# A change to a kernel

A Trainium2 kernel in raw Bass. Each change is traced through the code before it is run; then its result is given, and at the end why.

## The inputs

From the reference program:

~~~python
kernel_name = 'mk_adj_resnorm_d1_adj_r2_5a28fe'
_drawn_inputs = setup_inputs
def setup_inputs(seed: int=0):
    np.random.seed(seed)
    _w = jnp.asarray
    def _rec_inputs():
        import jax
        import jax.numpy as jnp
        _gk = jax.random.key(seed)
        x = 7.22e-05 + 1 * jax.random.normal(jax.random.fold_in(_gk, 1), (128, 128, 512), jnp.float32)
        _a = jax.random.bernoulli(jax.random.fold_in(_gk, 2), 0.125, (128, 128, 128))
        _a = jnp.logical_or(_a, jnp.swapaxes(_a, -1, -2))
        _a = jnp.logical_or(_a, jnp.eye(128, dtype=bool))
        _af = _a.astype(jnp.float32)
        _af = _af * jax.random.uniform(jax.random.fold_in(_gk, 3), (128, 128, 128), jnp.float32, 0.05, 4.42607)
        adj = _af
        return (x, adj)
    x, adj = _rec_inputs()
    def _L0_gnn_setup():
        import jax, jax.numpy as jnp
        import numpy as np
        NUM_HEADS = 16
        key = jax.random.key(seed)
        ks = jax.random.split(key, 7)
        B, N, D = (16, 256, 512)
        return {'x': jax.random.normal(ks[0], (B, N, D), dtype=jnp.float32), 'spatial_encoding': jax.random.normal(ks[1], (B, N, N), dtype=jnp.float32), 'edge_encoding': jax.random.normal(ks[2], (B, N, N), dtype=jnp.float32), 'Wq': jax.random.normal(ks[3], (D, D), dtype=jnp.float32) * D ** (-0.5), 'Wk': jax.random.normal(ks[4], (D, D), dtype=jnp.float32) * D ** (-0.5), 'Wv': jax.random.normal(ks[5], (D, D), dtype=jnp.float32) * D ** (-0.5), 'Wo': jax.random.normal(ks[6], (D, D), dtype=jnp.float32) * D ** (-0.5)}
    _L0_gnn_all = _L0_gnn_setup()
    _L0_gnn_in = {k: v for k, v in _L0_gnn_all.items() if k in ('Wq', 'Wk', 'Wv', 'Wo')}
    del _L0_gnn_all
    return {'x': x, 'adj': adj, 'L0_gnn_Wq': _L0_gnn_in['Wq'], 'L0_gnn_Wk': _L0_gnn_in['Wk'], 'L0_gnn_Wv': _L0_gnn_in['Wv'], 'L0_gnn_Wo': _L0_gnn_in['Wo']}
def setup_inputs(seed=0):
    import zlib
    import numpy as np
    out = dict(_drawn_inputs(seed))
    spreads = {}
    factors = {}
    for name, (base, spread) in spreads.items():
        noise = np.random.default_rng([zlib.crc32(name.encode()), seed]).standard_normal(out[name].shape)
        drawn = base * np.exp(spread * noise) if base else spread * noise
        out[name] = jnp.asarray(drawn.astype(out[name].dtype))
    for name, factor in factors.items():
        out[name] = (out[name] * factor).astype(out[name].dtype)
    return out
~~~

## The kernel

This version passes the check below. Parts that the changes do not touch are left out, as marked.

~~~python
from contextlib import ExitStack
import concourse.bass as bass
from concourse import mybir
F32 = mybir.dt.float32
F32R = mybir.dt.float32r
U8 = mybir.dt.uint8
I32 = mybir.dt.int32
ALU = mybir.AluOpType
ACT = mybir.ActivationFunctionType
AX = mybir.AxisListType
P = 128
GRAPHS = 128
NODES = 128
D = 512
HEADS = 16
HD = D // HEADS
CH = D // P
TILES = CH
TH = HEADS // TILES
GG = 4
GROUPS = GRAPHS // GG
PHASES = GROUPS * TILES
PAIR = 2
BANKS = 3
BLOCK = 32
BLOCKS = NODES // BLOCK
SCALE = float(D) ** -0.5
EPS = 1e-5
BIG = 3.0e38
INF = float("inf")
ORDER = "kqvo"
WEIGHT = {"q": 0, "k": 1, "v": 2, "o": 3}
PLAN = [[("k", 1, 0), ("q", 1, 0), ("v", 3, 0), ("o", 3, -2)],
# ... lines 34 to 36 left out
FIRST_PLAN = [[("q", 1, 0), ("v", 0, 0), ("v", 1, 0), ("v", 2, 0)],
# ... lines 38 to 40 left out
LAST_PLAN = [PLAN[0],
# ... lines 42 to 44 left out
BEFORE = [("k", 0, 0), ("q", 0, 0), ("k", 1, 0)]
O_LAG = GG + 1
LAST = PHASES - 1
AFTER = [("o", 0, -1), ("o", 1, -1), ("o", 2, -1), ("o", 3, -1)]
def slots(f):
    g, t = f // TILES, f % TILES
    if f < 0:
        plan, g = BEFORE, 0
    elif f == PHASES:
        plan = AFTER
    elif g == GROUPS - 1:
        plan = LAST_PLAN[t]
    else:
        plan = PLAN[t] if g else FIRST_PLAN[t]
    return [(kind, g + ahead, index) for kind, index, ahead in plan if g + ahead >= 0]
def count(kind, g, index):
    return GG * g + index + 1
def bank_uses():
    uses = [use for f in range(-1, PHASES) for use in slots(f)]
    return uses + [use for use in slots(PHASES) if use[2] != 1]
USES = bank_uses()
USE = {use: u for u, use in enumerate(USES)}
def o_slot(g, tile):
    return tile + TILES * (g % PAIR)
def window_chunk(f):
    g, t = f // TILES, f % TILES
    chunk = {3: (g + 2, 1), 0: (g + 1, 2), 1: (g + 1, 3)}.get(t)
    return chunk if chunk and 2 <= chunk[0] < GROUPS else None
def late_chunk(f):
    g, t = f // TILES, f % TILES
    return (g + 2, 0) if t == 2 and g + 2 < GROUPS else None
def loaded_chunk(f):
    g, t = f // TILES, f % TILES
    chunk = {1: (g + 2, 0), 2: (g + 2, 1), 3: (g + 2, 2), 0: (g + 1, 3)}[t]
    return chunk if 2 <= chunk[0] < GROUPS else None
def build(nc, xt_d, x_d, adj_d, wq_d, wk_d, wv_d, wo_d, out_d, blocks_d):
    ctx = ExitStack()
    with ctx:
        def sb(name, shape, dt=F32):
            return ctx.enter_context(nc.sbuf_tensor(name, shape, dt))
        def bank(name):
            return ctx.enter_context(nc.psum_tensor(name, [P, 512], F32))
        def sem(name):
            return ctx.enter_context(nc.semaphore(name))
# ... lines 89 to 98 left out
        neg_a = sb("neg_a", [P, GG, TH, NODES])
        e_sb = sb("e_sb", [P, GG, TH, NODES])
        e_b = sb("e_b", [P, GG * TH * NODES])
        e_t = sb("e_t", [P, GG * TH * NODES])
        o_hi = sb("o_hi", [P, PAIR * TILES, 512], F32R)
        o_lo = sb("o_lo", [P, PAIR * TILES, 512], F32R)
        ident = sb("ident", [P, P])
        constants = sb("constants", [P, 5])
        ones, eps, minus_half, one_and_half, minus_one = (constants[:, c:c + 1] for c in range(5))
        neg_max = sb("neg_max", [P, GG, TH])
        is_zero = sb("is_zero", [P, 2 * TH * NODES // 4], I32)
        folded_once = sb("folded_once", [P, 2 * TH, 16], I32)
        folded_twice = sb("folded_twice", [P, 2 * TH, 8], I32)
        folded = sb("folded", [P, 2, 2 * TH, 4], I32)
        all_zero = sb("all_zero", [P, 2, 2 * TH])
        sums = sb("sums", [P, GG, TH])
        recip = sb("recip", [P, GG, TH])
        nonzero = sb("nonzero", [P, GG, TH])
# ... lines 117 to 133 left out
        ps_o = bank("ps_o")
        consts = sem("consts")
        CONSTS = 11
# ... lines 137 to 142 left out
        x_loaded = [sem(f"x_loaded{i}") for i in range(GG)]
# ... lines 144 to 149 left out
        made = {kind: sem(f"{kind}_made") for kind in "qkvo"}
        v_copied = sem("v_copied")
        q_copied = sem("q_copied")
        k_copied = sem("k_copied")
        scores_done = sem("scores_done")
        biased = sem("biased")
        zero_step = sem("zero_step")
        folded_done = sem("folded_done")
        min_done = sem("min_done")
        exp_done = sem("exp_done")
        transposed = sem("transposed")
        saved = [sem(f"saved{half}") for half in range(2)]
        moved = sem("moved")
# ... lines 163 to 165 left out
        nonzero_done = sem("nonzero_done")
        recip_done = sem("recip_done")
        r_done = sem("r_done")
        normalised = sem("normalised")
        o_hi_done = sem("o_hi_done")
        o_lo_done = sem("o_lo_done")
        added = sem("added")
        stats_done = sem("stats_done")
# ... lines 174 to 181 left out
        xt_stage |= {(1, c): e_t[:, 512 * c:512 * (c + 1)] for c in range(CH)}
        def x_row(g, i):
            return v_sb[:, 1 - g % PAIR, i, :] if g == GROUPS - 1 else x_sb[:, i, :]
        def product_bank(kind, g, index):
            return ps_s[0] if (kind, g, index) == ("o", GROUPS - 1, 1) else ps_w[USE[kind, g, index] % BANKS]
        def turned_bank(i):
            return ps_s[(1, 2, 3, 1)[i]]
        def last_values_bank(half):
            return ps_s[2] if half else ps_o
        block = ctx.enter_context(nc.Block())
        @block.sync
        def _(sp):
            def stage_w(kind, c):
                sp.dma_start(w_stage[kind][:, c], {"q": wq_d, "v": wv_d, "o": wo_d}[kind][:, c]
                             ).then_inc(w_loaded[kind, c], 16)
            def stage_chunk(g, c):
                sp.dma_start(xt_stage[g, c], xt_d[g, c]).then_inc(xt_staged[g, c], 16)
            def load_chunk(chunk):
                if chunk is None:
                    return
                g, c = chunk
                if g > 2 or c >= 2:
                    before = CH * g + c - 2
                    sp.wait_ge(xt_hi_done, before + 1)
                    sp.wait_ge(xt_lo_done, before + 1 - CH)
                sp.dma_start(xt_raw[:, c % 2, :], xt_d[g, c]).then_inc(xt_loaded[c % 2], 16)
            def store(n):
                g, i = n // GG, n % GG
                if n >= 0:
                    sp.wait_ge(normed, n + 1)
                    sp.dma_start(out_d[g, :, i, :], x_row(g, i)).then_inc(stored[i], 16)
            def load_x(n):
                g, i = n // GG, n % GG
                if n < 0 or g == GROUPS - 1:
                    return
                if n == 0:
                    sp.wait_ge(w_hi_done, 4 * CH)
                    sp.wait_ge(wo_lo_done, CH)
                if g:
                    sp.wait_ge(stored[i], 16 * g)
                sp.dma_start(x_sb[:, i, :], x_d[g, :, i, :]).then_inc(x_loaded[i], 16)
            def save_blocks(f, half):
                sp.wait_ge(transposed, 2 * f + half + 1)
                sp.dma_start(blocks_d[f % 2, :, :, half], blocks_half[:, half]
                             ).then_inc(saved[half], 16)
# ... lines 227 to 249 left out
            for f in range(PHASES):
                g, t = f // TILES, f % TILES
                if f:
                    save_blocks(f - 1, 1)
                store(f - O_LAG - 2)
                load_x(f - GG)
                load_chunk(loaded_chunk(f))
                if t == 0 and g + 1 < GROUPS:
                    if g:
                        sp.wait_ge(biased, GG * f)
                    sp.dma_start(adj_sb[:, (g + 1) % PAIR], adj_d[g + 1]).then_inc(adj_loaded[(g + 1) % PAIR], 16)
                if f:
                    move_blocks(f - 1)
                if f == LAST - 1:
                    sp.wait_ge(values_done, GG * (GROUPS - 1))
                    sp.dma_start(v_sb[:, 1 - (GROUPS - 1) % PAIR], x_d[GROUPS - 1]).then_inc(last_x_loaded, 16)
                if f < LAST:
                    save_blocks(f, 0)
            for n in range(LAST - O_LAG - 1, GRAPHS):
                store(n)
            for i in range(GG):
                sp.wait_ge(stored[i], 16 * GROUPS)
        @block.gpsimd
        def _(pool):
# ... lines 274 to 284 left out
            pool.wait_ge(consts, CONSTS)
            def rest(out, whole, hi):
                return pool.tensor_tensor(out, whole, hi.bitcast(F32), ALU.subtract)
            def zeros(f, half):
                n = 2 * f + half
                rows = neg_a[:, 2 * half:2 * half + 2].rearrange("p i h n -> p (i h n)")
                pool.wait_ge(biased, GG * f + 2 * half + 2)
                if n:
                    pool.wait_ge(folded_done, n)
                pool.tensor_scalar(is_zero[:, :].bitcast(U8), rows, 0.0, None, ALU.is_equal).then_inc(zero_step, 1)
                words = is_zero[:, :].rearrange("p (r c) -> p r c", r=2 * TH)
                pool.wait_ge(zero_step, 3 * n + 1)
                pool.tensor_tensor(folded_once[:, :, :], words[:, :, 0:16], words[:, :, 16:32], ALU.add).then_inc(zero_step, 1)
                pool.wait_ge(zero_step, 3 * n + 2)
                pool.tensor_tensor(folded_twice[:, :, :], folded_once[:, :, 0:8], folded_once[:, :, 8:16],
                                   ALU.add).then_inc(zero_step, 1)
                if f:
                    pool.wait_ge(min_done, n - 1)
                pool.wait_ge(zero_step, 3 * n + 3)
                pool.tensor_tensor(folded[:, half], folded_twice[:, :, 0:4], folded_twice[:, :, 4:8],
                                   ALU.add).then_inc(folded_done, 1)
            def chunk_lo(chunk):
                if chunk:
                    g, c = chunk
                    pool.wait_ge(xt_hi_done, CH * g + c + 1)
                    rest(xt_lo[:, g % PAIR, c, :], xt_raw[:, c % 2, :], xt_hi[:, g % PAIR, c, :]).then_inc(xt_lo_done, 1)
            def ln(f, s):
                todo = slots(f)
                if not -len(todo) <= s < len(todo) or todo[s][0] != "o":
                    return
                _, g, i = todo[s]
                n = count("o", g, i)
                ve, minus_mean, y, vy, vyy, half, left = (ln_tmp[:, c:c + 1] for c in range(7))
                def own(c):
                    pool.wait_ge(pool_step, 8 * (n - 1) + c)
                if n > 1:
                    pool.wait_ge(rstd_done, n - 1)
                pool.wait_ge(mean_done, n)
                pool.tensor_tensor(ve, mean_var[:, i, 1:2], eps, ALU.add).then_inc(pool_step, 1)
                pool.tensor_tensor(minus_mean, mean_var[:, i, 0:1], minus_one, ALU.mult).then_inc(pool_step, 1)
                own(1)
                pool.tensor_tensor(y, ve, minus_half, ALU.pow).then_inc(pool_step, 1)
                own(3)
                pool.tensor_tensor(vy, ve, y, ALU.mult).then_inc(pool_step, 1)
                own(4)
                pool.tensor_tensor(vyy, vy, y, ALU.mult).then_inc(pool_step, 1)
                own(5)
                pool.tensor_tensor(half, vyy, minus_half, ALU.mult).then_inc(pool_step, 1)
                own(6)
                pool.tensor_tensor(left, half, one_and_half, ALU.add).then_inc(pool_step, 1)
                own(7)
                pool.tensor_tensor(rstd[:, i:i + 1], y, left, ALU.mult).then_inc(pool_step, 1)
                own(8)
                pool.tensor_tensor(shift[:, i:i + 1], minus_mean, rstd[:, i:i + 1], ALU.mult).then_inc(rstd_done, 1)
            def ln_two(g, half, call):
# ... lines 340 to 346 left out
                def own(c):
                    pool.wait_ge(pool_step, 8 * call + c)
                pool.wait_ge(rstd_done, n)
                pool.wait_ge(mean_done, n + 2)
                pool.tensor_tensor(ve, moments[:, :, 1], eps, ALU.add).then_inc(pool_step, 1)
                pool.tensor_tensor(minus_mean, moments[:, :, 0], minus_one, ALU.mult).then_inc(pool_step, 1)
                own(1)
                pool.tensor_tensor(y, ve, minus_half, ALU.pow).then_inc(pool_step, 1)
                own(3)
                pool.tensor_tensor(vy, ve, y, ALU.mult).then_inc(pool_step, 1)
                own(4)
                pool.tensor_tensor(vyy, vy, y, ALU.mult).then_inc(pool_step, 1)
                own(5)
                pool.tensor_tensor(half_vyy, vyy, minus_half, ALU.mult).then_inc(pool_step, 1)
                own(6)
                pool.tensor_tensor(left, half_vyy, one_and_half, ALU.add).then_inc(pool_step, 1)
                own(7)
                pool.tensor_tensor(to_rstd[:, two], y, left, ALU.mult).then_inc(pool_step, 1)
                own(8)
                pool.tensor_tensor(to_shift[:, two], minus_mean, to_rstd[:, two], ALU.mult).then_inc(rstd_done, 2)
            for c in range(CH):
                pool.wait_ge(xt_hi_done, CH + c + 1)
                rest(xt_lo[:, 1, c, :], xt_stage[1, c], xt_hi[:, 1, c, :]).then_inc(xt_lo_done, 1)
            for c in range(CH):
                pool.wait_ge(w_hi_done, 3 * CH + c + 1)
                rest(w_lo[:, WEIGHT["o"], c, :], w_stage["o"][:, c], w_hi[:, WEIGHT["o"], c, :]).then_inc(wo_lo_done, 1)
            for f in range(PHASES):
                chunk_lo(window_chunk(f))
                zeros(f, 0)
                zeros(f, 1)
                if f:
                    ln(f - 1, -1)
                chunk_lo(late_chunk(f))
# ... lines 380 to 383 left out
        def _(pe):
            def split_product(out, chunks, lhs_hi, lhs_lo, rhs_hi, rhs_lo, before=None, early=None):
                if before and early:
                    for c in range(chunks):
# ... lines 388 to 401 left out
            def wait_bank(u):
                if u >= BANKS:
                    kind, g, index = USES[u - BANKS]
                    free = {"k": k_copied, "q": q_copied, "v": v_copied, "o": added}[kind]
                    pe.wait_ge(free, count(kind, g, index))
            def weight_product(kind, g, index, before=None, early=None):
                u = USE[kind, g, index]
                wait_bank(u)
                out = product_bank(kind, g, index)[:, :]
                par = g % PAIR
                w, cols = WEIGHT[kind], slice(index * P, (index + 1) * P)
                if kind in "qk":
                    last = split_product(out, CH, lambda c: w_hi[:, w, c, cols], lambda c: w_lo[:, w, c, cols],
                                         lambda c: xt_hi[:, par, c, :], lambda c: xt_lo[:, par, c, :], before, early)
                elif kind == "v":
                    last = split_product(out, CH, lambda c: xt_hi[:, par, c, cols], lambda c: xt_lo[:, par, c, cols],
                                         lambda c: w_hi[:, w, c, :], lambda c: w_lo[:, w, c, :], before)
                else:
                    last = split_product(out, CH, lambda c: o_hi[:, o_slot(g, c), cols],
                                         lambda c: o_lo[:, o_slot(g, c), cols],
                                         lambda c: w_hi[:, w, c, :], lambda c: w_lo[:, w, c, :], before)
                last.then_inc(made[kind], 1)
            def first_product(kind, index):
                def early(c):
                    pe.wait_ge(xt_hi_done, c + 1)
                    pe.wait_ge(w_hi_done, c + 1)
                def before(c):
                    if kind == "k":
                        pe.wait_ge(xt0_lo_done, c + 1)
                    n = CH * ORDER.index(kind) + c + 1
                    pe.wait_ge(w_hi_done, n)
                    pe.wait_ge(w_lo_done, n)
                weight_product(kind, 0, index, before if index == 0 else None, early if kind == "k" else None)
            def turn(i):
                pe.wait_ge(biased, GG * PHASES)
                if i == GG - 1:
                    pe.wait_ge(turned_copied, 1)
                pe.wait_ge(normalised, 2 * LAST + i // 2 + 1)
                for h in range(TH):
                    last = pe.transpose(turned_bank(i)[:, h * P:(h + 1) * P], e_sb[:, i, h, :], ident[:, :])
                last.then_inc(turned, 1)
            def scores(f):
                pe.wait_ge(k_copied, f + 1)
                pe.wait_ge(q_copied, f + 1)
                if f:
                    pe.wait_ge(biased, GG * f)
                slot = f % TILES % 2
                for i in range(GG):
# ... lines 450 to 455 left out
            def values(f, quads, out):
                g, t = f // TILES, f % TILES
                if t == 0:
                    pe.wait_ge(v_copied, GG * (g + 1))
                if f:
                    pe.wait_ge(o_lo_done, f)
                if f < LAST:
                    pe.wait_ge(moved, 16 * BLOCKS * (f + 1))
                for i in quads:
                    if f == LAST:
                        pe.wait_ge(turned_copied, i + 1)
                    for h in range(TH):
                        cols = slice((TH * t + h) * HD, (TH * t + h + 1) * HD)
                        weights = t_plain[:, i, h, :] if f == LAST else t_blocks[:, :, i // 2, i % 2, h, :]
                        last = pe.matmul(out[HD * h:HD * (h + 1), i * P:(i + 1) * P],
                                         v_sb[:, g % PAIR, i, cols], weights, start=True, stop=True)
                last.then_inc(values_done, 1)
            def output(g, index):
                if index == 0:
                    if g == 0:
                        pe.wait_ge(w_hi_done, 4 * CH)
                        pe.wait_ge(wo_lo_done, CH)
                    pe.wait_ge(o_lo_done, TILES * (g + 1))
                weight_product("o", g, index)
            def last_output(index, tiles):
                g = GROUPS - 1
                w, cols, out = WEIGHT["o"], slice(index * P, (index + 1) * P), product_bank("o", g, index)[:, :]
                for c in tiles:
                    hi, lo = o_hi[:, o_slot(g, c), cols], o_lo[:, o_slot(g, c), cols]
                    pe.matmul(out, lo, w_hi[:, w, c, :], start=(c == 0), stop=False)
                    pe.matmul(out, hi, w_lo[:, w, c, :], start=False, stop=False)
                    last = pe.matmul(out, hi, w_hi[:, w, c, :], start=False, stop=(c == TILES - 1))
                return last
# ... lines 489 to 512 left out
            older, third, late = range(TILES - 2), (TILES - 2,), (TILES - 1,)
            pe.wait_ge(o_lo_done, LAST - 1)
            wait_bank(USE["o", GROUPS - 1, 0])
            last_output(0, older)
            pe.wait_ge(biased, GG * PHASES)
            last_output(1, older)
            wait_bank(USE["o", GROUPS - 1, 2])
# ... lines 520 to 522 left out
            turn(1)
            wait_bank(USE["o", GROUPS - 1, 3])
            last_output(3, older)
            pe.wait_ge(o_lo_done, LAST)
            last_output(0, third)
            last_output(1, third)
            values(LAST, (0, 1), last_values_bank(0))
            turn(2)
            turn(3)
            last_output(2, third)
            last_output(3, third)
            pe.wait_ge(o_lo_done, PHASES)
            last_output(0, late).then_inc(made["o"], 1)
            last_output(1, late).then_inc(made["o"], 1)
            values(LAST, (2, 3), last_values_bank(1))
            pe.wait_ge(o_lo_done, PHASES + 1)
            last_output(2, late).then_inc(made["o"], 1)
            last_output(3, late).then_inc(made["o"], 1)
        @block.scalar
        def _(act):
            def copy(out, in_, scale=1.0):
                return act.activation(out, in_, ACT.Copy, scale=scale)
            def take(f, s):
                todo = slots(f)
                if not -len(todo) <= s < len(todo) or todo[s][0] == "o":
                    return
                kind, g, index = todo[s]
                in_ = ps_w[USE[kind, g, index] % BANKS][:, :]
                act.wait_ge(made[kind], count(kind, g, index))
                if kind == "v":
                    copy(v_sb[:, g % PAIR, index, :], in_).then_inc(v_copied, 1)
                elif kind == "q":
                    copy(q_sb[:, index % 2, :], in_, SCALE).then_inc(q_copied, 1)
                else:
                    copy(k_sb[:, index % 2, :], in_).then_inc(k_copied, 1)
            def weight_hi(kind):
                for c in range(CH):
                    act.wait_ge(w_loaded[kind, c], 16)
                    copy(w_hi[:, WEIGHT[kind], c, :], w_stage[kind][:, c]).then_inc(w_hi_done, 1)
            def staged_hi(g, c):
                act.wait_ge(xt_staged[g, c], 16)
                copy(xt_hi[:, g, c, :], xt_stage[g, c]).then_inc(xt_hi_done, 1)
            def chunk_hi(chunk):
                if chunk:
                    g, c = chunk
                    if c == 0:
                        act.wait_ge(made["q"], TILES * (g - 1))
                    act.wait_ge(xt_loaded[c % 2], 16 * (2 * (g - 2) + c // 2 + 1))
                    copy(xt_hi[:, g % PAIR, c, :], xt_raw[:, c % 2, :]).then_inc(xt_hi_done, 1)
            def normalise(f, s):
                todo = slots(f)
                if -len(todo) <= s < len(todo) and todo[s][0] == "o":
                    _, g, i = todo[s]
                    n = count("o", g, i)
                    if f == LAST:
                        n = GG * (GROUPS - 1)
                    act.wait_ge(rstd_done, n)
                    row = x_row(g, i)
                    act.activation(row, row, ACT.Identity, scale=rstd[:, i:i + 1],
                                   bias=shift[:, i:i + 1]).then_inc(normed, 1)
            def normalise_last(i):
                act.wait_ge(rstd_done, GG * (GROUPS - 1) + 2 * (i // 2) + 2)
                row = x_row(GROUPS - 1, i)
                act.activation(row, row, ACT.Identity, scale=last_rstd[:, i:i + 1],
                               bias=last_shift[:, i:i + 1]).then_inc(normed, 1)
            def exps(f, i):
                if f and i % 2 == 0:
                    act.wait_ge(transposed, 2 * (f - 1) + i // 2 + 1)
                act.wait_ge(biased, count("t", f, i))
                for h in range(TH):
                    last = act.activation(e_sb[:, i, h, :], neg_a[:, i, h, :], ACT.Exp, scale=-1.0,
                                          bias=neg_max[:, i, h:h + 1], accum_out=sums[:, i, h:h + 1])
                last.then_inc(exp_done, 1)
            def turned_out(i):
                act.wait_ge(values_done, LAST)
                act.wait_ge(turned, i + 1)
                copy(t_plain[:, i].rearrange("p a b -> p (a b)"), turned_bank(i)[:, :]).then_inc(turned_copied, 1)
            def values_hi(f):
                g, t = f // TILES, f % TILES
                if g > 1:
                    act.wait_ge(made["o"], GG * (g - 1))
                act.wait_ge(values_done, f + 1)
                copy(o_hi[:, o_slot(g, t), :], ps_o[:, :]).then_inc(o_hi_done, 1)
            def values_hi_half(half):
                cols = slice(2 * P * half, 2 * P * (half + 1))
                bank = last_values_bank(half)
                act.wait_ge(made["o"], GG * (GROUPS - 2))
                act.wait_ge(values_done, PHASES + half)
                copy(o_hi[:, o_slot(GROUPS - 1, TILES - 1), cols], bank[:, cols]).then_inc(o_hi_done, 1)
            for c in range(CH):
                act.dma_start(w_stage["k"][:, c], wk_d[:, c]).then_inc(w_loaded["k", c], 16)
            for c in range(CH):
                staged_hi(0, c)
                act.wait_ge(w_loaded["k", c], 16)
                copy(w_hi[:, WEIGHT["k"], c, :], w_stage["k"][:, c]).then_inc(w_hi_done, 1)
            weight_hi("q")
            take(-1, 0)
# ... lines 620 to 622 left out
                staged_hi(1, c)
            take(-1, 2)
            for f in range(PHASES):
                if f > 1:
                    values_hi(f - 2)
                chunk_hi(window_chunk(f))
                if f == 0:
                    act.wait_ge(w_lo_done, 2 * CH)
                for i in range(GG):
                    exps(f, i)
                    if i % 2:
                        take(f, i // 2)
                if f == 0:
                    weight_hi("o")
                else:
                    normalise(f - 1, -1)
                chunk_hi(late_chunk(f))
                for s in range(2, len(slots(f))):
                    take(f, s)
            values_hi(LAST - 1)
            turned_out(0)
            turned_out(1)
# ... lines 645 to 653 left out
        def _(dve):
            def rest(out, whole, hi):
                return dve.tensor_tensor(out, whole, hi.bitcast(F32), ALU.subtract)
            def weight_lo(kind, c):
                dve.wait_ge(w_hi_done, CH * ORDER.index(kind) + c + 1)
                w = WEIGHT[kind]
                rest(w_lo[:, w, c, :], w_stage[kind][:, c], w_hi[:, w, c, :]).then_inc(w_lo_done, 1)
            def double_adj(g):
                dve.wait_ge(adj_loaded[g % PAIR], 16 * (g // PAIR + 1))
                adj = adj_sb[:, g % PAIR].rearrange("p a b -> p (a b)")
                dve.tensor_scalar(adj, adj, 2.0, None, ALU.mult).then_inc(adj_done, 1)
            def values_lo(f):
                g, t = f // TILES, f % TILES
                slot = o_slot(g, t)
                dve.wait_ge(o_hi_done, f + 1)
                rest(o_lo[:, slot, :], ps_o[:, :], o_hi[:, slot, :]).then_inc(o_lo_done, 1)
            def values_lo_half(half):
                cols = slice(2 * P * half, 2 * P * (half + 1))
                bank = last_values_bank(half)
                slot = o_slot(GROUPS - 1, TILES - 1)
                dve.wait_ge(o_hi_done, PHASES + half)
                rest(o_lo[:, slot, cols], bank[:, cols], o_hi[:, slot, cols]).then_inc(o_lo_done, 1)
            def add(f, s):
                todo = slots(f)
                if not -len(todo) <= s < len(todo) or todo[s][0] != "o":
                    return
                kind, g, i = todo[s]
                n = count(kind, g, i)
                row = x_row(g, i)
                if g < GROUPS - 1:
                    dve.wait_ge(x_loaded[i], 16 * (g + 1))
                elif i == 0:
                    dve.wait_ge(last_x_loaded, 16)
                dve.wait_ge(made["o"], n)
                dve.tensor_tensor(row, product_bank(kind, g, i)[:, :], row, ALU.add).then_inc(added, 1)
            def moments(f, s):
                todo = slots(f)
                if not -len(todo) <= s < len(todo) or todo[s][0] != "o":
                    return
                kind, g, i = todo[s]
                n = count(kind, g, i)
                dve.wait_ge(added, n)
                if n > 2:
                    dve.wait_ge(mean_done, n - 2)
                dve.bn_stats(ln_stats[:, i % 2], x_row(g, i)).then_inc(stats_done, 1)
                dve.wait_ge(stats_done, n)
                dve.bn_aggr((last_mean_var if g == GROUPS - 1 else mean_var)[:, i, :], ln_stats[:, i % 2]).then_inc(mean_done, 1)
            def bias(f):
                g = f // TILES
                dve.wait_ge(scores_done, f + 1)
                dve.wait_ge(adj_done, g + 1)
                if f:
                    dve.wait_ge(exp_done, GG * f)
                    dve.wait_ge(folded_done, 2 * f)
                for i in range(GG):
                    for h in range(TH):
                        last = dve.tensor_tensor_reduce(
                            out=neg_a[:, i, h, :], in0=ps_s[h][:, i * NODES:(i + 1) * NODES],
                            in1=adj_sb[:, g % PAIR, i, :], scale=-1.0, scalar=INF, op0=ALU.add, op1=ALU.min,
                            accum_out=neg_max[:, i, h:h + 1])
                    last.then_inc(biased, 1)
            def any_nonzero(f, half):
                n = 2 * f + half
                two = slice(2 * half, 2 * half + 2)
                if n:
                    dve.wait_ge(nonzero_done, n)
                dve.wait_ge(folded_done, n + 1)
                dve.tensor_reduce(all_zero[:, half], folded[:, half].bitcast(U8), AX.X, ALU.add).then_inc(min_done, 1)
                if f:
                    dve.wait_ge(r_done, n - 1)
                dve.wait_ge(min_done, n + 1)
                dve.tensor_scalar(nonzero[:, two].rearrange("p i h -> p (i h)"), all_zero[:, half], float(NODES), None,
                                  ALU.not_equal).then_inc(nonzero_done, 1)
            def reciprocals(f, half):
                n = 2 * f + half
                two = slice(2 * half, 2 * half + 2)
                if f:
                    dve.wait_ge(r_done, n - 1)
                dve.wait_ge(exp_done, GG * f + 2 * half + 2)
                dve.reciprocal(recip[:, two], sums[:, two]).then_inc(recip_done, 1)
            def normalise(f, half):
                n = 2 * f + half
                two = slice(2 * half, 2 * half + 2)
                if f:
                    dve.wait_ge(normalised, 2 * (f - 1) + half + 1)
                dve.wait_ge(recip_done, n + 1)
                dve.wait_ge(nonzero_done, n + 1)
                dve.scalar_tensor_tensor(out=r_inv[:, two], in0=recip[:, two], scalar=0.0, in1=nonzero[:, two],
                                         op0=ALU.max, op1=ALU.mult).then_inc(r_done, 1)
                dve.wait_ge(r_done, n + 1)
                dve.scalar_tensor_tensor(out=e_sb[:, two].rearrange("p i h n -> p (i h) n"),
                                         in0=e_sb[:, two].rearrange("p i h n -> p (i h) n"), scalar=BIG,
                                         in1=r_inv[:, two].rearrange("p i h -> p (i h)").unsqueeze(2
                                         ).to_broadcast([P, 2 * TH, NODES]),
                                         op0=ALU.min, op1=ALU.mult).then_inc(normalised, 1)
            def turn_blocks(f, half):
                if f:
                    dve.wait_ge(saved[half], 16 * f)
                dve.wait_ge(normalised, 2 * f + half + 1)
                dve.transpose(blocks[:, half],
                              e_sb[:, 2 * half:2 * half + 2].rearrange("p i h (b j) -> p (i h) b j", b=BLOCKS)
                              ).then_inc(transposed, 1)
            for c in range(CH):
                dve.wait_ge(xt_hi_done, c + 1)
                rest(xt_lo[:, 0, c, :], xt_stage[0, c], xt_hi[:, 0, c, :]).then_inc(xt0_lo_done, 1)
                weight_lo("k", c)
            for c in range(CH):
# ... lines 761 to 763 left out
            double_adj(0)
            dve.wait_ge(xt0_lo_done, CH)
            for f in range(PHASES):
                if f:
                    add(f - 1, -1)
                bias(f)
                if f:
                    moments(f - 1, -1)
                if f > 1:
                    values_lo(f - 2)
                if f % TILES == TILES - 1 and f < LAST:
                    double_adj(f // TILES + 1)
                for half in range(2):
                    any_nonzero(f, half)
                    reciprocals(f, half)
                    normalise(f, half)
                    if f < LAST:
# ... lines 781 to 792 left out
def kernel(x, adj, L0_gnn_Wq, L0_gnn_Wk, L0_gnn_Wv, L0_gnn_Wo):
# ... lines 794 to 797 left out
    def turned(w):
        return np.ascontiguousarray(np.asarray(w).T.reshape(CH, P, D).transpose(1, 0, 2))
# ... lines 800 to 810 left out
    aps = [nc.dram_tensor(name, a.shape, F32, kind="ExternalInput").ap() for name, a in arrays.items()]
    out = nc.dram_tensor("out", [GROUPS, NODES, GG, D], F32, kind="ExternalOutput").ap()
    blocks = nc.dram_tensor("blocks", [2, P, BLOCKS, 2, 2 * TH * BLOCK], F32, kind="Internal").ap()
# ... lines 814 to 818 left out
~~~

## The check

Each version is built for the chip and then run in the instruction-level simulator with its race detector on. The run must end, and the outputs must be finite and agree with the reference within bounds. A version can fail by a data race, a semaphore race, a deadlock, NaN or inf, wrong values, a read of memory that it has not written, or a refusal by the build. The simulator fills memory that was never written with NaN and refuses most reads of bytes that still belong to an earlier tile.

## Change 1, to the kernel above

~~~diff
--- before.py
+++ after.py
@@ -3,8 +3,6 @@
 from concourse import mybir
 F32 = mybir.dt.float32
 F32R = mybir.dt.float32r
-U8 = mybir.dt.uint8
-I32 = mybir.dt.int32
 ALU = mybir.AluOpType
 ACT = mybir.ActivationFunctionType
 AX = mybir.AxisListType
@@ -45,6 +43,7 @@
 BEFORE = [("k", 0, 0), ("q", 0, 0), ("k", 1, 0)]
 O_LAG = GG + 1
 LAST = PHASES - 1
+LATE_O = GRAPHS - GG - 2
 AFTER = [("o", 0, -1), ("o", 1, -1), ("o", 2, -1), ("o", 3, -1)]
 def slots(f):
     g, t = f // TILES, f % TILES
@@ -65,7 +64,7 @@
 USES = bank_uses()
 USE = {use: u for u, use in enumerate(USES)}
 def o_slot(g, tile):
-    return tile + TILES * (g % PAIR)
+    return tile + TILES * (g % PAIR) if tile < TILES - 1 else tile
 def window_chunk(f):
     g, t = f // TILES, f % TILES
     chunk = {3: (g + 2, 1), 0: (g + 1, 2), 1: (g + 1, 3)}.get(t)
@@ -100,17 +99,16 @@
         e_sb = sb("e_sb", [P, GG, TH, NODES])
         e_b = sb("e_b", [P, GG * TH * NODES])
         e_t = sb("e_t", [P, GG * TH * NODES])
-        o_hi = sb("o_hi", [P, PAIR * TILES, 512], F32R)
-        o_lo = sb("o_lo", [P, PAIR * TILES, 512], F32R)
+        y_sb = sb("y_sb", [P, 512])
+        o_sb = sb("o_sb", [P, 512])
+        o_hi = sb("o_hi", [P, PAIR * TILES - 1, 512], F32R)
+        o_lo = sb("o_lo", [P, PAIR * TILES - 1, 512], F32R)
         ident = sb("ident", [P, P])
         constants = sb("constants", [P, 5])
         ones, eps, minus_half, one_and_half, minus_one = (constants[:, c:c + 1] for c in range(5))
         neg_max = sb("neg_max", [P, GG, TH])
-        is_zero = sb("is_zero", [P, 2 * TH * NODES // 4], I32)
-        folded_once = sb("folded_once", [P, 2 * TH, 16], I32)
-        folded_twice = sb("folded_twice", [P, 2 * TH, 8], I32)
-        folded = sb("folded", [P, 2, 2 * TH, 4], I32)
-        all_zero = sb("all_zero", [P, 2, 2 * TH])
+        neg_min = sb("neg_min", [P, GG, TH])
+        abs_max = sb("abs_max", [P, GG, TH])
         sums = sb("sums", [P, GG, TH])
         recip = sb("recip", [P, GG, TH])
         nonzero = sb("nonzero", [P, GG, TH])
@@ -153,9 +151,8 @@
         k_copied = sem("k_copied")
         scores_done = sem("scores_done")
         biased = sem("biased")
-        zero_step = sem("zero_step")
-        folded_done = sem("folded_done")
         min_done = sem("min_done")
+        abs_done = sem("abs_done")
         exp_done = sem("exp_done")
         transposed = sem("transposed")
         saved = [sem(f"saved{half}") for half in range(2)]
@@ -167,6 +164,10 @@
         recip_done = sem("recip_done")
         r_done = sem("r_done")
         normalised = sem("normalised")
+        o_copied = sem("o_copied")
+        values_copied = sem("values_copied")
+        last_added = sem("last_added")
+        last_lo_done = sem("last_lo_done")
         o_hi_done = sem("o_hi_done")
         o_lo_done = sem("o_lo_done")
         added = sem("added")
@@ -251,8 +252,8 @@
                 g, t = f // TILES, f % TILES
                 if f:
                     save_blocks(f - 1, 1)
-                store(f - O_LAG - 2)
-                load_x(f - GG)
+                store(f - O_LAG - 3)
+                load_x(f - O_LAG)
                 load_chunk(loaded_chunk(f))
                 if t == 0 and g + 1 < GROUPS:
                     if g:
@@ -265,7 +266,8 @@
                     sp.dma_start(v_sb[:, 1 - (GROUPS - 1) % PAIR], x_d[GROUPS - 1]).then_inc(last_x_loaded, 16)
                 if f < LAST:
                     save_blocks(f, 0)
-            for n in range(LAST - O_LAG - 1, GRAPHS):
+            load_x(PHASES - O_LAG)
+            for n in range(LAST - O_LAG - 2, GRAPHS):
                 store(n)
             for i in range(GG):
                 sp.wait_ge(stored[i], 16 * GROUPS)
@@ -285,29 +287,23 @@
             pool.wait_ge(consts, CONSTS)
             def rest(out, whole, hi):
                 return pool.tensor_tensor(out, whole, hi.bitcast(F32), ALU.subtract)
-            def zeros(f, half):
-                n = 2 * f + half
-                rows = neg_a[:, 2 * half:2 * half + 2].rearrange("p i h n -> p (i h n)")
-                pool.wait_ge(biased, GG * f + 2 * half + 2)
-                if n:
-                    pool.wait_ge(folded_done, n)
-                pool.tensor_scalar(is_zero[:, :].bitcast(U8), rows, 0.0, None, ALU.is_equal).then_inc(zero_step, 1)
-                words = is_zero[:, :].rearrange("p (r c) -> p r c", r=2 * TH)
-                pool.wait_ge(zero_step, 3 * n + 1)
-                pool.tensor_tensor(folded_once[:, :, :], words[:, :, 0:16], words[:, :, 16:32], ALU.add).then_inc(zero_step, 1)
-                pool.wait_ge(zero_step, 3 * n + 2)
-                pool.tensor_tensor(folded_twice[:, :, :], folded_once[:, :, 0:8], folded_once[:, :, 8:16],
-                                   ALU.add).then_inc(zero_step, 1)
-                if f:
-                    pool.wait_ge(min_done, n - 1)
-                pool.wait_ge(zero_step, 3 * n + 3)
-                pool.tensor_tensor(folded[:, half], folded_twice[:, :, 0:4], folded_twice[:, :, 4:8],
-                                   ALU.add).then_inc(folded_done, 1)
             def chunk_lo(chunk):
                 if chunk:
                     g, c = chunk
                     pool.wait_ge(xt_hi_done, CH * g + c + 1)
                     rest(xt_lo[:, g % PAIR, c, :], xt_raw[:, c % 2, :], xt_hi[:, g % PAIR, c, :]).then_inc(xt_lo_done, 1)
+            def add(f, s):
+                todo = slots(f)
+                if todo[s][0] == "o":
+                    _, g, i = todo[s]
+                    row = x_row(g, i)
+                    pool.wait_ge(x_loaded[i], 16 * (g + 1))
+                    pool.wait_ge(o_copied, count("o", g, i))
+                    pool.tensor_tensor(row, y_sb[:, :], row, ALU.add).then_inc(added, 1)
+            def values_lo(f):
+                pool.wait_ge(values_copied, f + 1)
+                rest(o_lo[:, o_slot(f // TILES, f % TILES), :], o_sb[:, :], o_hi[:, o_slot(f // TILES, f % TILES), :]
+                     ).then_inc(o_lo_done, 1)
             def ln(f, s):
                 todo = slots(f)
                 if not -len(todo) <= s < len(todo) or todo[s][0] != "o":
@@ -371,9 +367,11 @@
                 pool.wait_ge(w_hi_done, 3 * CH + c + 1)
                 rest(w_lo[:, WEIGHT["o"], c, :], w_stage["o"][:, c], w_hi[:, WEIGHT["o"], c, :]).then_inc(wo_lo_done, 1)
             for f in range(PHASES):
+                if f:
+                    add(f - 1, -1)
                 chunk_lo(window_chunk(f))
-                zeros(f, 0)
-                zeros(f, 1)
+                if f > 1:
+                    values_lo(f - 2)
                 if f:
                     ln(f - 1, -1)
                 chunk_lo(late_chunk(f))
@@ -402,8 +400,11 @@
             def wait_bank(u):
                 if u >= BANKS:
                     kind, g, index = USES[u - BANKS]
-                    free = {"k": k_copied, "q": q_copied, "v": v_copied, "o": added}[kind]
-                    pe.wait_ge(free, count(kind, g, index))
+                    free = {"k": k_copied, "q": q_copied, "v": v_copied, "o": o_copied}[kind]
+                    n = count(kind, g, index)
+                    if kind == "o" and n > LATE_O:
+                        free, n = last_added, n - LATE_O
+                    pe.wait_ge(free, n)
             def weight_product(kind, g, index, before=None, early=None):
                 u = USE[kind, g, index]
                 wait_bank(u)
@@ -457,8 +458,10 @@
                 g, t = f // TILES, f % TILES
                 if t == 0:
                     pe.wait_ge(v_copied, GG * (g + 1))
-                if f:
-                    pe.wait_ge(o_lo_done, f)
+                if f == LAST:
+                    pe.wait_ge(last_lo_done, 1)
+                elif f:
+                    pe.wait_ge(values_copied, f)
                 if f < LAST:
                     pe.wait_ge(moved, 16 * BLOCKS * (f + 1))
                 for i in quads:
@@ -523,7 +526,7 @@
             turn(1)
             wait_bank(USE["o", GROUPS - 1, 3])
             last_output(3, older)
-            pe.wait_ge(o_lo_done, LAST)
+            pe.wait_ge(last_lo_done, 1)
             last_output(0, third)
             last_output(1, third)
             values(LAST, (0, 1), last_values_bank(0))
@@ -531,11 +534,11 @@
             turn(3)
             last_output(2, third)
             last_output(3, third)
-            pe.wait_ge(o_lo_done, PHASES)
+            pe.wait_ge(last_lo_done, 2)
             last_output(0, late).then_inc(made["o"], 1)
             last_output(1, late).then_inc(made["o"], 1)
             values(LAST, (2, 3), last_values_bank(1))
-            pe.wait_ge(o_lo_done, PHASES + 1)
+            pe.wait_ge(last_lo_done, 3)
             last_output(2, late).then_inc(made["o"], 1)
             last_output(3, late).then_inc(made["o"], 1)
         @block.scalar
@@ -544,12 +547,18 @@
                 return act.activation(out, in_, ACT.Copy, scale=scale)
             def take(f, s):
                 todo = slots(f)
-                if not -len(todo) <= s < len(todo) or todo[s][0] == "o":
+                if not -len(todo) <= s < len(todo):
                     return
                 kind, g, index = todo[s]
+                if kind == "o" and count(kind, g, index) > LATE_O:
+                    return
                 in_ = ps_w[USE[kind, g, index] % BANKS][:, :]
                 act.wait_ge(made[kind], count(kind, g, index))
-                if kind == "v":
+                if kind == "o":
+                    if g or index:
+                        act.wait_ge(added, count(kind, g, index) - 1)
+                    copy(y_sb[:, :], in_).then_inc(o_copied, 1)
+                elif kind == "v":
                     copy(v_sb[:, g % PAIR, index, :], in_).then_inc(v_copied, 1)
                 elif kind == "q":
                     copy(q_sb[:, index % 2, :], in_, SCALE).then_inc(q_copied, 1)
@@ -599,14 +608,21 @@
                 copy(t_plain[:, i].rearrange("p a b -> p (a b)"), turned_bank(i)[:, :]).then_inc(turned_copied, 1)
             def values_hi(f):
                 g, t = f // TILES, f % TILES
-                if g > 1:
+                if t == TILES - 1 and g:
+                    act.wait_ge(made["o"], GG * g)
+                elif g > 1:
                     act.wait_ge(made["o"], GG * (g - 1))
                 act.wait_ge(values_done, f + 1)
                 copy(o_hi[:, o_slot(g, t), :], ps_o[:, :]).then_inc(o_hi_done, 1)
+                if f < LAST - 1:
+                    if f:
+                        act.wait_ge(o_lo_done, f)
+                    act.wait_ge(o_hi_done, f + 1)
+                    copy(o_sb[:, :], ps_o[:, :]).then_inc(values_copied, 1)
             def values_hi_half(half):
                 cols = slice(2 * P * half, 2 * P * (half + 1))
                 bank = last_values_bank(half)
-                act.wait_ge(made["o"], GG * (GROUPS - 2))
+                act.wait_ge(made["o"], GG * (GROUPS - 1))
                 act.wait_ge(values_done, PHASES + half)
                 copy(o_hi[:, o_slot(GROUPS - 1, TILES - 1), cols], bank[:, cols]).then_inc(o_hi_done, 1)
             for c in range(CH):
@@ -623,6 +639,8 @@
                 staged_hi(1, c)
             take(-1, 2)
             for f in range(PHASES):
+                if f and slots(f - 1)[-1][0] == "o":
+                    take(f - 1, -1)
                 if f > 1:
                     values_hi(f - 2)
                 chunk_hi(window_chunk(f))
@@ -635,10 +653,12 @@
                 if f == 0:
                     weight_hi("o")
                 else:
-                    normalise(f - 1, -1)
+                    normalise(f - 2, -1)
                 chunk_hi(late_chunk(f))
                 for s in range(2, len(slots(f))):
-                    take(f, s)
+                    if slots(f)[s][0] != "o":
+                        take(f, s)
+            normalise(LAST - 1, -1)
             values_hi(LAST - 1)
             turned_out(0)
             turned_out(1)
@@ -663,16 +683,15 @@
                 adj = adj_sb[:, g % PAIR].rearrange("p a b -> p (a b)")
                 dve.tensor_scalar(adj, adj, 2.0, None, ALU.mult).then_inc(adj_done, 1)
             def values_lo(f):
-                g, t = f // TILES, f % TILES
-                slot = o_slot(g, t)
+                slot = o_slot(f // TILES, f % TILES)
                 dve.wait_ge(o_hi_done, f + 1)
-                rest(o_lo[:, slot, :], ps_o[:, :], o_hi[:, slot, :]).then_inc(o_lo_done, 1)
+                rest(o_lo[:, slot, :], ps_o[:, :], o_hi[:, slot, :]).then_inc(last_lo_done, 1)
             def values_lo_half(half):
                 cols = slice(2 * P * half, 2 * P * (half + 1))
                 bank = last_values_bank(half)
                 slot = o_slot(GROUPS - 1, TILES - 1)
                 dve.wait_ge(o_hi_done, PHASES + half)
-                rest(o_lo[:, slot, cols], bank[:, cols], o_hi[:, slot, cols]).then_inc(o_lo_done, 1)
+                rest(o_lo[:, slot, cols], bank[:, cols], o_hi[:, slot, cols]).then_inc(last_lo_done, 1)
             def add(f, s):
                 todo = slots(f)
                 if not -len(todo) <= s < len(todo) or todo[s][0] != "o":
@@ -685,14 +704,17 @@
                 elif i == 0:
                     dve.wait_ge(last_x_loaded, 16)
                 dve.wait_ge(made["o"], n)
-                dve.tensor_tensor(row, product_bank(kind, g, i)[:, :], row, ALU.add).then_inc(added, 1)
+                dve.tensor_tensor(row, product_bank(kind, g, i)[:, :], row, ALU.add).then_inc(last_added, 1)
             def moments(f, s):
                 todo = slots(f)
                 if not -len(todo) <= s < len(todo) or todo[s][0] != "o":
                     return
                 kind, g, i = todo[s]
                 n = count(kind, g, i)
-                dve.wait_ge(added, n)
+                if n > LATE_O:
+                    dve.wait_ge(last_added, n - LATE_O)
+                else:
+                    dve.wait_ge(added, n)
                 if n > 2:
                     dve.wait_ge(mean_done, n - 2)
                 dve.bn_stats(ln_stats[:, i % 2], x_row(g, i)).then_inc(stats_done, 1)
@@ -704,7 +726,7 @@
                 dve.wait_ge(adj_done, g + 1)
                 if f:
                     dve.wait_ge(exp_done, GG * f)
-                    dve.wait_ge(folded_done, 2 * f)
+                    dve.wait_ge(abs_done, f)
                 for i in range(GG):
                     for h in range(TH):
                         last = dve.tensor_tensor_reduce(
@@ -712,18 +734,19 @@
                             in1=adj_sb[:, g % PAIR, i, :], scale=-1.0, scalar=INF, op0=ALU.add, op1=ALU.min,
                             accum_out=neg_max[:, i, h:h + 1])
                     last.then_inc(biased, 1)
-            def any_nonzero(f, half):
-                n = 2 * f + half
-                two = slice(2 * half, 2 * half + 2)
-                if n:
-                    dve.wait_ge(nonzero_done, n)
-                dve.wait_ge(folded_done, n + 1)
-                dve.tensor_reduce(all_zero[:, half], folded[:, half].bitcast(U8), AX.X, ALU.add).then_inc(min_done, 1)
-                if f:
-                    dve.wait_ge(r_done, n - 1)
-                dve.wait_ge(min_done, n + 1)
-                dve.tensor_scalar(nonzero[:, two].rearrange("p i h -> p (i h)"), all_zero[:, half], float(NODES), None,
-                                  ALU.not_equal).then_inc(nonzero_done, 1)
+            def any_nonzero(f):
+                dve.wait_ge(biased, GG * (f + 1))
+                dve.tensor_reduce(neg_min[:, :].rearrange("p a b -> p (a b)"),
+                                  neg_a[:, :].rearrange("p a b c -> p (a b) c"), AX.X, ALU.max).then_inc(min_done, 1)
+                if f:
+                    dve.wait_ge(nonzero_done, f)
+                dve.wait_ge(min_done, f + 1)
+                dve.scalar_tensor_tensor(out=abs_max[:, :], in0=neg_max[:, :], scalar=-1.0, in1=neg_min[:, :],
+                                         op0=ALU.mult, op1=ALU.max).then_inc(abs_done, 1)
+                if f:
+                    dve.wait_ge(r_done, 2 * f)
+                dve.wait_ge(abs_done, f + 1)
+                dve.tensor_scalar(nonzero[:, :], abs_max[:, :], 0.0, None, ALU.is_gt).then_inc(nonzero_done, 1)
             def reciprocals(f, half):
                 n = 2 * f + half
                 two = slice(2 * half, 2 * half + 2)
@@ -737,7 +760,7 @@
                 if f:
                     dve.wait_ge(normalised, 2 * (f - 1) + half + 1)
                 dve.wait_ge(recip_done, n + 1)
-                dve.wait_ge(nonzero_done, n + 1)
+                dve.wait_ge(nonzero_done, f + 1)
                 dve.scalar_tensor_tensor(out=r_inv[:, two], in0=recip[:, two], scalar=0.0, in1=nonzero[:, two],
                                          op0=ALU.max, op1=ALU.mult).then_inc(r_done, 1)
                 dve.wait_ge(r_done, n + 1)
@@ -764,17 +787,13 @@
             double_adj(0)
             dve.wait_ge(xt0_lo_done, CH)
             for f in range(PHASES):
-                if f:
-                    add(f - 1, -1)
                 bias(f)
                 if f:
                     moments(f - 1, -1)
-                if f > 1:
-                    values_lo(f - 2)
                 if f % TILES == TILES - 1 and f < LAST:
                     double_adj(f // TILES + 1)
+                any_nonzero(f)
                 for half in range(2):
-                    any_nonzero(f, half)
                     reciprocals(f, half)
                     normalise(f, half)
                     if f < LAST:
~~~

### Trace

1. Hunks in order.
- Imports: `U8`, `I32` removed.
- `LATE_O = GRAPHS - GG - 2` = 122.
- `o_slot`: tile 3 always goes to slot 3; `o_hi`, `o_lo` shrink to 7 slots.
- Buffers: `y_sb`, `o_sb`, `neg_min`, `abs_max` added; the `is_zero`/`folded` family and `all_zero` removed.
- Semaphores: `zero_step`, `folded_done` removed; `abs_done`, `o_copied`, `values_copied`, `last_added`, `last_lo_done` added.
- SP: `store` and `load_x` each one phase later, one extra `load_x`, tail start 120.
- Pool: `zeros` removed; `add` and `values_lo` added.
- PE: `wait_bank`, `values` and the tail waits renamed.
- Act: `take` handles "o", `values_hi` also fills `o_sb`, `normalise` runs one phase later.
- DVE: early `add` and `values_lo` removed, `any_nonzero` rebuilt, late counters renamed.

2. Space. Added: `y_sb` and `o_sb` 4096 bytes, `neg_min` and `abs_max` 128. Removed: two slots 4096, then 1024+512+256+256+64 = 2112. The net is 1984 bytes less.

3. Slots of `o_hi`/`o_lo`. Even groups use 0,1,2,3; odd groups use 4,5,6,3. The maximum is 6, inside 7. Is shared slot 3 overwritten early? For t=3, g>0, Act waits `made["o"] >= GG * g`, so all four output products of group g-1 are complete. For g=1 this is 4, for g=15 it is 60. The last group goes through `values_hi_half`, which waits `GG * (GROUPS - 1)` = 124, all of group 30. The `o_lo` writer follows through `values_copied` or `o_hi_done`. Tiles 0 to 2 keep the two-group wait. `PLAN[0]` puts o3 of group g-2 in phase 4g, so product m sits in phase m+5, up to m = 122. Product (g-1,3) lies in phase 4g+4, while `values_hi(4g+3)` runs in Act iteration 4g+5. No circular wait there.

4. Who copies each output product? `take(f-1,-1)` in Act iteration f handles m=f-6, and f=127 gives m=121, count 122 = `LATE_O`. Pool `add(f-1,-1)` covers the same set. Larger counts return from `take` and belong to DVE. At f=4, slots(4) filters out group -1, so the last entry is v and both sides skip. Could `take(f, i // 2)` copy an "o" a second time at s=0 or 1? `PLAN[0]` has k,q there. Several plan rows are left out; the printed `normalise` special case for `LAST` suggests phase 127 holds counts 123 and 124, which `take` refuses. Nothing printed shows a duplicate.

5. `y_sb` handshake. Act waits `added >= count-1` before writing, except for the very first product; Pool waits `o_copied >= count` before reading. For m=0 nothing precedes; for m=60 Act waits `added` 60 and Pool waits `o_copied` 61. The buffer cannot be overwritten early or read before it is written. Pool touches only SBUF here, respecting the PSUM ban in the Trainium skill's "PSUM — Partial Sum Buffer".

6. Bank release. `wait_bank` uses `o_copied` for counts up to 122, otherwise `last_added` with count-122. Early banks are read only by Act, late ones by DVE, and the increment sits on the reader itself. Reading the final order as (30,1),(30,2),(30,3),(31,0),(31,2),(31,3), bank (31,0) waits `o_copied` 122, (31,2) waits `last_added` 1, and (31,3) waits 2. Each is reachable.

7. `ps_o` release. `values(f)` now waits `values_copied >= f`. That increment is on the `o_sb` copy, issued after `act.wait_ge(o_hi_done, f + 1)`, so both reads of `ps_o` are finished. `values(126)` waits 126, supplied by `values_hi(125)`, since 125 < `LAST - 1`. `values_hi(126)` skips `o_sb`; DVE then reads `ps_o`, and `values(127)` waits `last_lo_done` 1. The DVE tail call lies in left-out lines; the old counts, 127 then 128 and 129, imply it exists there.

8. `o_sb` and `o_lo_done`. Act waits `o_lo_done >= f` before refilling `o_sb`; Pool waits `values_copied >= f+1`. Pool's last `values_lo` is 125, bringing `o_lo_done` to 126. The remaining printed waits are `LAST - 1` = 126 and `TILES * (g+1)` at most 124. The former waits of 127, 128 and 129 became `last_lo_done` 1, 2, 3. No unreachable printed wait.

9. x rows. SP iteration f runs `store(f-8)` and `load_x(f-5)`; the latter waits for store f-9, issued one iteration earlier. Iteration 127 stores 119 and loads 122; then 123 is loaded and stores run from 120. Nothing is skipped or doubled. Act iteration f normalises m=f-7; iteration 127 gives 120, and the new `normalise(LAST - 1, -1)` gives 121. `store(f-8)` needs `normed` f-7, produced in Act iteration f-1.

10. Does later normalising let Pool overwrite `rstd`/`shift` for row i? The chain is normalise(m-4), `normed`, store, `stored[i]`, `load_x(m)`, `x_loaded[i]`, `add(m)`, `added`, moments, `mean_done`, `ln(m)`. It is complete, and also covers `mean_var`.

11. Deadlock across iteration f. Act `take(f-1,-1)` needs PE phase f-1 and Pool's previous add. Pool `add` needs that copy and an x row loaded in SP iteration f-1. Pool `values_lo(f-2)` stands before `ln(f-1)`, so its wait for DVE moments does not hold back `o_lo_done`. At f=5, `output(0,0)` wants `o_lo_done` 4, which is `values_lo(3)` in Pool iteration 5. Act's refill needs `o_lo_done` f-2, from Pool iteration f-1. All edges point backwards; the PE loop itself is left out.

12. `any_nonzero`. `neg_max` holds min(-a), and the reduce gives max(-a). `max(-neg_max, neg_min)` is max|a|, positive exactly when some entry is nonzero, matching the old zero count unequal to 128. RAW: `biased` 4(f+1), `min_done`, `abs_done`, `nonzero_done` f+1. WAR: `bias` waits `abs_done >= f`, protecting `neg_a`, `neg_max` and `neg_min`; `abs_max` waits `nonzero_done` f; `nonzero` waits `r_done` 2f. At f=0 the guards are skipped, at f=64 they are 64, 64 and 128. Same-engine dependencies are waited for explicitly, the read-after-write ones in line with the Trainium skill's "VectorE: DVE Perf Modes". Shapes are [P,16] from [P,16,128], and [P,4,4] elsewhere.

13. Waits removed with `zeros`: Pool no longer waits `biased`. `chunk_lo` is still guarded by `xt_hi_done`, behind Act's `made["q"]` wait. Staging aliases (174 to 181) and the `kernel` body are partly left out; whether any stage lies on `o_hi` or `o_lo` cannot be read.

14. Weighing: no printed line yields a fault. The riskiest access is the write to shared slot 3, closed by `act.wait_ge(made["o"], GG * g)` and its last-group counterpart 124. The residual doubt is in the unprinted plan rows and tail lines. The version is expected to pass.

Verdict before the run: it passes the check (chance of passing: 89 in 100).

### Result

The version passed the check.

## Why change 1 passed

A near version deadlocked:

~~~text
DeadlockException: Deadlock detected!
simulate(): machine quiescent with 38 timeline(s) still parked — deadlock:
  core 0 I-17060: parked on SemWait { wait: SyncWait { sync_type: semaphore, id: 166, ant_name: Some("last_added"), wait_mode: sem_ge_imm, wait_value: Some(2), wait_reg: None }, receive_overhead_ns: 29 }
  core 0 I-22402: parked on SemWait { wait: SyncWait { sync_type: semaphore, id: 159, ant_name: Some("values_done"), wait_mode: sem_ge_imm, wait_value: Some(128), wait_reg: None }, receive_overhead_ns: 8 }
[cut]
~~~

From that version to this one:

~~~diff
--- before.py
+++ after.py
@@ -65,5 +65,5 @@
 USE = {use: u for u, use in enumerate(USES)}
 def o_slot(g, tile):
-    return tile + TILES * (g % PAIR)
+    return tile + TILES * (g % PAIR) if tile < TILES - 1 else tile
 def window_chunk(f):
     g, t = f // TILES, f % TILES
@@ -102,6 +102,6 @@
         y_sb = sb("y_sb", [P, 512])
         o_sb = sb("o_sb", [P, 512])
-        o_hi = sb("o_hi", [P, PAIR * TILES, 512], F32R)
-        o_lo = sb("o_lo", [P, PAIR * TILES, 512], F32R)
+        o_hi = sb("o_hi", [P, PAIR * TILES - 1, 512], F32R)
+        o_lo = sb("o_lo", [P, PAIR * TILES - 1, 512], F32R)
         ident = sb("ident", [P, P])
         constants = sb("constants", [P, 5])
@@ -267,4 +267,5 @@
                 if f < LAST:
                     save_blocks(f, 0)
+            load_x(PHASES - O_LAG)
             for n in range(LAST - O_LAG - 2, GRAPHS):
                 store(n)
@@ -608,5 +609,7 @@
             def values_hi(f):
                 g, t = f // TILES, f % TILES
-                if g > 1:
+                if t == TILES - 1 and g:
+                    act.wait_ge(made["o"], GG * g)
+                elif g > 1:
                     act.wait_ge(made["o"], GG * (g - 1))
                 act.wait_ge(values_done, f + 1)
@@ -620,5 +623,5 @@
                 cols = slice(2 * P * half, 2 * P * (half + 1))
                 bank = last_values_bank(half)
-                act.wait_ge(made["o"], GG * (GROUPS - 2))
+                act.wait_ge(made["o"], GG * (GROUPS - 1))
                 act.wait_ge(values_done, PHASES + half)
                 copy(o_hi[:, o_slot(GROUPS - 1, TILES - 1), cols], bank[:, cols]).then_inc(o_hi_done, 1)
~~~

The easiest break is the last ordinary x row. The loop's `load_x(f - O_LAG)` has `O_LAG` = 5, so f = 127 loads row 122. Row 123 (g = 30, i = 3) is fetched only by `load_x(PHASES - O_LAG)`, after the loop. Its own guard, `stored[3]` at 16 * 30 = 480, is met by `store(119)` from iteration 127.

The near version lacks that line. `x_loaded[3]` stops at 30 loads, 480, while the DVE `add` for group 30 waits `16 * (g + 1)` = 496. That product has count 124, so it should raise `last_added` to 124 - 122 = 2. The message shows a wait for exactly `last_added` 2. It is likely PE's `wait_bank(USE["o", GROUPS - 1, 3])`, which stands before `values(LAST, (0, 1), ...)`. Hence `values_done` 128, which `values_hi_half(0)` awaits as `PHASES + half`, never comes. The rule, a semaphore wait needs enough increments, comes from the code and the message.

The other differing lines share slot 3 between groups. `act.wait_ge(made["o"], GG * g)`, with 124 for the last group, keeps the older readers finished first. The near version had 8 separate slots, so its run does not test them.

The trace in hindsight. The forecast was right. Step 9 decided it: "iteration 127 stores 119 and loads 122; then 123 is loaded". Step 14 instead ranked slot 3 as riskiest; step 3 closes that with waits of `GG * g` and 124.
Step 11 is false in "All edges point backwards": `output(0,0)` in PE phase 5 waits on `values_lo(3)` in Pool iteration 5, and Pool `add` waits on Act's copy of the same iteration.
Step 4's phase 127 contents, step 6's use order and step 7's DVE tail call rested on left-out lines. The pass settles for the simulator the doubts over plan rows, tail lines and staging aliases; a chip was not run.

To carry over. When a prefetch call inside a loop is shifted later by one trip, recount the last index it reaches and check that a call after the loop issues the remaining load, since a consumer's semaphore threshold still counts it.
